# Double-buffering the split probabilities between the softmax and their DMA transpose

A Trainium2 kernel in raw Bass, reviewed for correctness before it was run.

## The reference

~~~python
import numpy as np
import jax
import jax.numpy as jnp
def _softmax(x, axis=-1):
    return jax.nn.softmax(x, axis=axis)
def _gelu(x):
    return jax.nn.gelu(x, approximate=True)
def _silu(x):
    return jax.nn.silu(x)
def _sigmoid(x):
    return jax.nn.sigmoid(x)
def _layernorm(x, axis=-1, eps=1e-05):
    m = jnp.mean(x, axis=axis, keepdims=True)
    v = jnp.var(x, axis=axis, keepdims=True)
    return (x - m) / jnp.sqrt(v + eps)
def _scatter_add(tgt, idx, src, axis=0):
    return tgt.at[idx].add(src)
def _segment_sum(src, seg, n):
    return jax.ops.segment_sum(src, seg, n)
kernel_name = 'mk_adj_preln_d1_adj_r2_1b1718'
def setup_inputs(seed: int=0):
    np.random.seed(seed)
    _w = jnp.asarray
    def _rec_inputs():
        import jax
        import jax.numpy as jnp
        _gk = jax.random.key(seed)
        x = -0.0001538 + 1 * jax.random.normal(jax.random.fold_in(_gk, 1), (128, 128, 384), jnp.float32)
        _a = jax.random.bernoulli(jax.random.fold_in(_gk, 2), 0.125, (128, 128, 128))
        _a = jnp.logical_or(_a, jnp.swapaxes(_a, -1, -2))
        _a = jnp.logical_or(_a, jnp.eye(128, dtype=bool))
        adj = _a
        return (x, adj)
    x, adj = _rec_inputs()
    def _L0_gnn_setup():
        import jax, jax.numpy as jnp
        import numpy as np
        B, S, H = (4, 1024, 384)
        NUM_HEADS = 6
        HEAD_SIZE = H // NUM_HEADS
        NEG = -9000000000000000.0
        def _heads(x):
            b, s, _ = x.shape
            return x.reshape(b, s, NUM_HEADS, HEAD_SIZE).transpose(0, 2, 1, 3)
        key = jax.random.key(seed)
        ks = jax.random.split(key, 10)
        seq_inputs = jax.random.normal(ks[0], (B, S, H), dtype=jnp.float32)
        gm = jax.random.randint(ks[1], (B, S, S), 0, 2) > 0
        graph_mask = gm | jnp.eye(S, dtype=bool)[None]
        sc = 1.0 / np.sqrt(H)
        Wq = jax.random.normal(ks[2], (H, H), dtype=jnp.float32) * sc
        bq = jnp.zeros((H,), dtype=jnp.float32)
        Wk = jax.random.normal(ks[3], (H, H), dtype=jnp.float32) * sc
        bk = jnp.zeros((H,), dtype=jnp.float32)
        Wv = jax.random.normal(ks[4], (H, H), dtype=jnp.float32) * sc
        bv = jnp.zeros((H,), dtype=jnp.float32)
        Wf = jax.random.normal(ks[5], (H, H), dtype=jnp.float32) * sc
        bf = jnp.zeros((H,), dtype=jnp.float32)
        return {'seq_inputs': seq_inputs, 'Wq': Wq, 'bq': bq, 'Wk': Wk, 'bk': bk, 'Wv': Wv, 'bv': bv, 'Wf': Wf, 'bf': bf, 'graph_mask': graph_mask}
    _L0_gnn_all = _L0_gnn_setup()
    _L0_gnn_in = {k: v for k, v in _L0_gnn_all.items() if k in ('Wq', 'bq', 'Wk', 'bk', 'Wv', 'bv', 'Wf', 'bf')}
    del _L0_gnn_all
    return {'x': x, 'adj': adj, 'L0_gnn_Wq': _L0_gnn_in['Wq'], 'L0_gnn_bq': _L0_gnn_in['bq'], 'L0_gnn_Wk': _L0_gnn_in['Wk'], 'L0_gnn_bk': _L0_gnn_in['bk'], 'L0_gnn_Wv': _L0_gnn_in['Wv'], 'L0_gnn_bv': _L0_gnn_in['bv'], 'L0_gnn_Wf': _L0_gnn_in['Wf'], 'L0_gnn_bf': _L0_gnn_in['bf']}
def reference(x, adj, L0_gnn_Wq, L0_gnn_bq, L0_gnn_Wk, L0_gnn_bk, L0_gnn_Wv, L0_gnn_bv, L0_gnn_Wf, L0_gnn_bf):
    import jax
    import jax.numpy as jnp
    def _L0_gnn_ref(seq_inputs, Wq, bq, Wk, bk, Wv, bv, Wf, bf, graph_mask):
        import jax, jax.numpy as jnp
        import numpy as np
        B, S, H = (4, 1024, 384)
        NUM_HEADS = 6
        HEAD_SIZE = H // NUM_HEADS
        NEG = -9000000000000000.0
        def _heads(x):
            b, s, _ = x.shape
            return x.reshape(b, s, NUM_HEADS, HEAD_SIZE).transpose(0, 2, 1, 3)
        q = _heads(seq_inputs @ Wq + bq)
        k = _heads(seq_inputs @ Wk + bk)
        v = _heads(seq_inputs @ Wv + bv)
        scores = jnp.einsum('bhqd,bhkd->bhqk', q, k) / np.sqrt(HEAD_SIZE)
        bias = jnp.where(graph_mask, 0.0, NEG)[:, None]
        probs = jax.nn.softmax(scores + bias, axis=-1)
        ctx = jnp.einsum('bhqk,bhkd->bhqd', probs, v)
        ctx = ctx.transpose(0, 2, 1, 3).reshape(seq_inputs.shape[0], seq_inputs.shape[1], H)
        return ctx @ Wf + bf
    h = jnp.maximum(_layernorm(x, axis=-1), 0.0)
    x = x + _L0_gnn_ref(h, L0_gnn_Wq, L0_gnn_bq, L0_gnn_Wk, L0_gnn_bk, L0_gnn_Wv, L0_gnn_bv, L0_gnn_Wf, L0_gnn_bf, adj)
    return x
_drawn_inputs = setup_inputs
def setup_inputs(seed=0):
    import zlib
    import numpy as np
    out = dict(_drawn_inputs(seed))
    spreads = {'L0_gnn_bq': (0.0, 0.8),
     'L0_gnn_bk': (0.0, 0.8),
     'L0_gnn_bv': (0.0, 0.1),
     'L0_gnn_bf': (0.0, 0.1)}
    factors = {}
    for name, (base, spread) in spreads.items():
        noise = np.random.default_rng([zlib.crc32(name.encode()), seed]).standard_normal(out[name].shape)
        drawn = base * np.exp(spread * noise) if base else spread * noise
        out[name] = jnp.asarray(drawn.astype(out[name].dtype))
    for name, factor in factors.items():
        out[name] = (out[name] * factor).astype(out[name].dtype)
    return out
~~~

## The kernel before

This version passed the check below.

~~~python
from contextlib import ExitStack
import concourse.bass as bass
from concourse import mybir
F32 = mybir.dt.float32
F16 = mybir.dt.float16
I32 = mybir.dt.int32
U8 = mybir.dt.uint8
ALU = mybir.AluOpType
ACT = mybir.ActivationFunctionType
AX = mybir.AxisListType
GRAPHS, NODES, FEAT = 128, 128, 384
HEADS, HEAD = 6, 64
PAIRS = HEADS // 2
KT = FEAT // 128
GROUP = 4
COLS = GROUP * NODES
DUOS = GRAPHS // 2
RING = 4
NEG = -9000000000000000.0
EPS = 1e-5
SCALE = 1.0 / HEAD ** 0.5
LOAD, STATS, NORM, TURN, AHEAD, VALUES = 7, 6, 5, 4, 2, 1
CONTEXT, LATE = 2, 3
EXPONENT = 0x7F800000
TOP = 16.0
TINY = 2.0 ** -100
FIRST, LOOP_END = 4, 56
ENDING, FINAL = DUOS - 2, DUOS - 1
def graph_attention(nc, x, adj, Wq, bq, Wk, bk, Wv, bv, Wf, bf, out):
    ctx = ExitStack()
    with ctx:
        def sb(name, shape, dt=F32):
            return ctx.enter_context(nc.sbuf_tensor(name, shape, dt))
        def ps(name, shape):
            return ctx.enter_context(nc.psum_tensor(name, shape, F32))
        def sem(name):
            return ctx.enter_context(nc.semaphore(name))
        w_raw = {n: sb(f"w_raw_{n}", [128, KT, FEAT]) for n in "qkvf"}
        w_hi = {n: sb(f"w_hi_{n}", [128, KT, FEAT], F16) for n in "qkvf"}
        w_lo = {n: sb(f"w_lo_{n}", [128, KT, FEAT], F16) for n in "qkvf"}
        qk_bias = sb("qk_bias", [128, 2, PAIRS])
        bv_col = sb("bv_col", [128, KT])
        bv_wide = sb("bv_wide", [128, KT, 128])
        bf_rows = sb("bf_rows", [128, FEAT])
        out_bias = sb("out_bias", [128, FEAT])
        largest = sb("largest", [128, 4])
        largest_bias = sb("largest_bias", [128, 2])
        overall = sb("overall", [4, 1])
        bounded = sb("bounded", [4, 1])
        power = sb("power", [4, 1])
        diagonal = sb("diagonal", [4, 4])
        inverse = sb("inverse", [128, 4])
        w_scale = sb("w_scale", [128, 4])
        step_of = sb("step_of", [128, 4])
        unscale = sb("unscale", [128, 2])
        ident = sb("ident", [128, 128])
        ones = sb("ones", [128, 128])
        minus_half = sb("minus_half", [128, 1])
        minus_one = sb("minus_one", [128, 1])
        eps = sb("eps", [128, 1])
        x_in = sb("x_in", [128, RING, 2, FEAT])
        x_res = sb("x_res", [128, RING, 2, FEAT])
        adj_in = sb("adj_in", [128, 2, GROUP, NODES], U8)
        mask = sb("mask", [128, 2, NODES])
        stats = sb("stats", [128, 2, 2, 6])
        moments = sb("moments", [128, 2, 2, 2])
        rstd = sb("rstd", [128, 2, 2, 2])
        shift = sb("shift", [128, 2, 2, 2])
        h = sb("h", [128, 2, KT, 2, NODES])
        h_parts = sb("h_parts", [128, 2, 2, KT * 2 * NODES], F16)
        ht = sb("ht", [128, 2, 2, 2 * KT, 2 * NODES], F16)
        q_hi = sb("q_hi", [128, 2, PAIRS, COLS], F16)
        q_lo = sb("q_lo", [128, 2, PAIRS, COLS], F16)
        k_hi = sb("k_hi", [128, 2, PAIRS, COLS], F16)
        k_lo = sb("k_lo", [128, 2, PAIRS, COLS], F16)
        v_hi = sb("v_hi", [128, RING, 2, FEAT], F16)
        v_lo = sb("v_lo", [128, RING, 2, FEAT], F16)
        s = sb("s", [128, 2, 2, HEADS, NODES])
        neg_max = sb("neg_max", [128, 2, 2, HEADS])
        sums = sb("sums", [128, 2, 2, HEADS])
        inv_sums = sb("inv_sums", [128, 2, 2, HEADS])
        parts = sb("parts", [128, 2, 2, HEADS * NODES], F16)
        pt = sb("pt", [128, 2, 2, 2 * HEADS, NODES], F16)
        ct_hi = sb("ct_hi", [128, 2, PAIRS, NODES], F16)
        ct_lo = sb("ct_lo", [128, 2, PAIRS, NODES], F16)
        y = sb("y", [128, 2, FEAT])
        ps_s = ps("ps_s", [128, 2, 2, 512])
        ps_qk = [ps(f"ps_qk{i}", [128, COLS]) for i in range(2)]
        ps_m = ps("ps_m", [128, 2, 512])
        w_loaded = {n: sem(f"w_loaded_{n}") for n in "qkvf"}
        b_loaded = sem("b_loaded")
        bv_loaded = sem("bv_loaded")
        bf_loaded = sem("bf_loaded")
        w_hi_ready = sem("w_hi_ready")
        w_lo_ready = sem("w_lo_ready")
        scale_step = sem("scale_step")
        largest_ready = sem("largest_ready")
        largest_ps = sem("largest_ps")
        diagonal_ready = sem("diagonal_ready")
        power_ps = sem("power_ps")
        scale_ready = sem("scale_ready")
        unscale_ready = sem("unscale_ready")
        pool_const = sem("pool_const")
        bv_ready = sem("bv_ready")
        ob_ps = sem("ob_ps")
        ob_ready = sem("ob_ready")
        x_loaded = [sem(f"x_loaded{r}") for r in range(RING)]
        xr_loaded = [sem(f"xr_loaded{r}") for r in range(RING)]
        adj_loaded = [sem(f"adj_loaded{p}") for p in range(2)]
        bn_done = sem("bn_done")
        moments_ready = sem("moments_ready")
        rstd_step = sem("rstd_step")
        norm_ready = sem("norm_ready")
        h_ready = sem("h_ready")
        h_hi_ready = sem("h_hi_ready")
        h_lo_ready = sem("h_lo_ready")
        h_turned = [sem(f"h_turned{i}") for i in range(2)]
        qk_ps = sem("qk_ps")
        qk_hi_ready = sem("qk_hi_ready")
        qk_out = sem("qk_out")
        v_ps = sem("v_ps")
        v_hi_ready = sem("v_hi_ready")
        v_ready = sem("v_ready")
        mask_ready = sem("mask_ready")
        scores_ps = sem("scores_ps")
        masked = sem("masked")
        max_ready = sem("max_ready")
        exp_done = sem("exp_done")
        inv_ready = sem("inv_ready")
        probs_ready = sem("probs_ready")
        parts_hi = sem("parts_hi")
        parts_lo = sem("parts_lo")
        turned = [sem(f"turned{i}") for i in range(2)]
        ct_ps = sem("ct_ps")
        ct_hi_ready = sem("ct_hi_ready")
        ct_lo_ready = sem("ct_lo_ready")
        proj_ps = sem("proj_ps")
        xb_ready = sem("xb_ready")
        y_ready = sem("y_ready")
        stored = [sem(f"stored{i}") for i in range(2)]
        def valid(u):
            return not isinstance(u, int) or 0 <= u < DUOS
        def wait(eng, semaphore, value):
            if not isinstance(value, int) or value > 0:
                eng.wait_ge(semaphore, value)
        def slots(eng, slot, weights=lambda t: None):
            for t in range(-LOAD, FIRST):
                weights(t)
                slot(t, t % RING)
            with eng.Fori(FIRST, LOOP_END - RING + 1, RING) as base:
                for i in range(RING):
                    slot(base + i, i)
            for t in range(LOOP_END, DUOS + LATE):
                slot(t, t % RING)
        TILE = [(0, 0), (1, 0), (1, 1), (0, 1), (1, 2), (0, 2)]
        x_rows = x.rearrange("g n f -> n g f")
        out_rows = out.rearrange("g n f -> n g f")
        adj_rows = adj.rearrange("g q k -> q g k")
        block = ctx.enter_context(nc.Block())
        @block.sync
        def _(sp):
            def load_weight(n, w):
                sp.dma_start(w_raw[n][:, :, :], w.rearrange("(k p) n -> p k n", p=128)).then_inc(w_loaded[n], 16)
            def weights(t):
                column = lambda b: b.rearrange("(k p) -> p k", p=128)
                if t == 1 - LOAD:
                    load_weight("q", Wq)
                    load_weight("k", Wk)
                if t == 2 - LOAD:
                    load_weight("v", Wv)
                    load_weight("f", Wf)
                    with nc.allow_non_contiguous_dma(reason="bias vectors, once"):
                        sp.dma_start(bv_col[:, :], column(bv)).then_inc(bv_loaded, 16)
                        for i, b in enumerate((bq, bk)):
                            sp.dma_start(qk_bias[:, i, :], column(b)).then_inc(b_loaded, 16)
                    sp.dma_start(bf_rows[:, :], bf.rearrange("(a n) -> a n", a=1).to_broadcast([128, FEAT])
                                 ).then_inc(bf_loaded, 16)
            def slot(t, k):
                static = isinstance(t, int)
                if valid(t + LOAD):
                    u, r = t + LOAD, (k + LOAD) % RING
                    if static and t < FIRST:
                        wait(sp, h_ready, u - RING + 1)
                    else:
                        wait(sp, h_lo_ready, t + TURN + 1)
                    sp.dma_start(x_in[:, r, :, :], x_rows[:, bass.ds(2 * u, 2), :]).then_inc(x_loaded[r], 16)
                if valid(t - LATE):
                    wait(sp, y_ready, 2 * (t - LATE) + 1)
                    sp.dma_start(out_rows[:, bass.ds(2 * (t - LATE), 1), :].rearrange("n g f -> n (g f)"), y[:, 0, :]
                                 ).then_inc(stored[0], 16)
                if valid(t + TURN):
                    u, b = t + TURN, (k + TURN) % 2
                    if static:
                        wait(sp, h_lo_ready, u + 1)
                        wait(sp, v_ps, 2 * t + 2)
                        wait(sp, qk_ps, 3 * t + 6 if t >= 0 else 0)
                    sp.dma_start_transpose(ht[:, ((k + TURN) % RING) // 2, (k + TURN) % 2, :, :].rearrange("p a (g n) -> p (a g) n", g=2),
                                           h_parts[:, b, :, :].rearrange("p a n -> p (a n)")).then_inc(h_turned[b], 16)
                if valid(t):
                    if not static or t >= FIRST:
                        wait(sp, parts_lo, 2 * t - 1)
                    sp.dma_start(x_res[:, k, :, :], x_rows[:, bass.ds(2 * t, 2), :]).then_inc(xr_loaded[k], 16)
                if valid(t - 1):
                    if static:
                        wait(sp, parts_lo, 2 * t - 1)
                    sp.dma_start_transpose(pt[:, (k - 1) % 2, 0, :, :], parts[:, 0, :, :].rearrange("p a n -> p (a n)")
                                           ).then_inc(turned[0], 16)
                if valid(t - LATE):
                    wait(sp, y_ready, 2 * (t - LATE) + 2)
                    sp.dma_start(out_rows[:, bass.ds(2 * (t - LATE) + 1, 1), :].rearrange("n g f -> n (g f)"), y[:, 1, :]
                                 ).then_inc(stored[1], 16)
                if valid(t - 1):
                    if static:
                        wait(sp, parts_lo, 2 * t)
                    sp.dma_start_transpose(pt[:, (k - 1) % 2, 1, :, :], parts[:, 1, :, :].rearrange("p a n -> p (a n)")
                                           ).then_inc(turned[1], 16)
                if k % 2 == 0 and valid(t + 2) and (not static or t >= -2):
                    at = 1 - k // 2
                    wait(sp, mask_ready, t)
                    sp.dma_start(adj_in[:, at, :, :], adj_rows[:, bass.ds(2 * t + GROUP, GROUP), :]
                                 ).then_inc(adj_loaded[at], 16)
            slots(sp, slot, weights)
            for i in range(2):
                sp.wait_ge(stored[i], 16 * DUOS)
        @block.tensor
        def _(pe):
            mm = nc.tensor.matmul
            def split_product(psum, parts_a, parts_b, inc):
                todo = [(a, b, i) for i in range(KT) for a, b in ((0, 0), (0, 1), (1, 0))]
                for n, (a, b, i) in enumerate(todo):
                    last = mm(psum, parts_a[a](i), parts_b[b](i), start=n == 0, stop=n == len(todo) - 1)
                last.then_inc(*inc)
            def output_bias():
                pe.wait_ge(bv_ready, 1)
                pe.wait_ge(w_loaded["f"], 16)
                for i in range(KT):
                    last = mm(ps_s[:, 0, 0, 0:FEAT], bv_wide[:, i, :], w_raw["f"][:, i, :], start=i == 0, stop=i == KT - 1)
                last.then_inc(ob_ps, 1)
            def weights(t):
                if t == -4:
                    pe.wait_ge(largest_ready, 1)
                    nc.tensor.transpose(ps_s[0:4, 0, 1, 0:128], largest[:, :], ident[:, :]).then_inc(largest_ps, 1)
                if t == -3:
                    pe.wait_ge(diagonal_ready, 1)
                    mm(ps_s[:, 0, 1, 128:132], ones[0:4, :], diagonal[:, :], start=True, stop=True).then_inc(power_ps, 1)
                    output_bias()
            pe.wait_ge(pool_const, 6)
            def slot(t, k):
                static = isinstance(t, int)
                def qk_tile(i):
                    if not valid(t + AHEAD):
                        return
                    tile = 3 * (k % 2) + i
                    wn, pair = "qk"[TILE[tile][0]], TILE[tile][1]
                    group, at = 1 - k // 2, slice(pair * 128, (pair + 1) * 128)
                    if k % 2 == 0 and i == 0:
                        for b in range(2):
                            wait(pe, h_turned[b], 8 * (t + AHEAD) + 16)
                    if static and t == -AHEAD and i < 2:
                        wait(pe, w_lo_ready, 1 + i)
                    wait(pe, qk_out, 3 * (t + AHEAD) + i - 1)
                    split_product(ps_qk[(k + i) % 2].rearrange("p (d n) -> p d n", d=2),
                                  [lambda i: w_hi[wn][:, i, at], lambda i: w_lo[wn][:, i, at]],
                                  [lambda i: ht[:, group, :, i, :], lambda i: ht[:, group, :, KT + i, :]], (qk_ps, 1))
                def values(i):
                    u = t + VALUES
                    if not valid(u):
                        return
                    ku = (k + VALUES) % RING
                    if i == 0:
                        wait(pe, ct_lo_ready, t - 2)
                        if static and u == 0:
                            wait(pe, w_lo_ready, 3)
                    else:
                        wait(pe, y_ready, 2 * (t - LATE) + 1)
                    at = slice(i * NODES, (i + 1) * NODES)
                    split_product(ps_m[:, i, 0:FEAT],
                                  [lambda n: ht[:, ku // 2, ku % 2, n, at], lambda n: ht[:, ku // 2, ku % 2, KT + n, at]],
                                  [lambda n: w_hi["v"][:, n, :], lambda n: w_lo["v"][:, n, :]], (v_ps, 1))
                def projection(i):
                    u = t - LATE
                    if not valid(u):
                        return
                    to = ps_m[:, 1 - i, 0:FEAT]
                    if static and u == FINAL:
                        to = ps_s[:, i, 0, 0:FEAT]
                        wait(pe, ct_lo_ready, u + 1 + i)
                    elif i == 0:
                        wait(pe, ct_lo_ready, u + 1)
                        if static and u == 0:
                            wait(pe, w_lo_ready, 4)
                    elif valid(t + VALUES):
                        wait(pe, v_ready, 2 * (t + VALUES) + 1)
                    split_product(to, [lambda n: ct_hi[:, i, n, :], lambda n: ct_lo[:, i, n, :]],
                                  [lambda n: w_hi["f"][:, n, :], lambda n: w_lo["f"][:, n, :]], (proj_ps, 1))
                def scores(i):
                    if not valid(t):
                        return
                    at = (k % 2) * 2 + i
                    cols = slice(at * NODES, (at + 1) * NODES)
                    wait(pe, masked, 2 * (t - 1) + 1 + i)
                    if i == 0 and k % 2 == 0:
                        wait(pe, qk_out, 3 * t + 6)
                    if static and t == 0 and i == 0:
                        wait(pe, ob_ready, 1)
                        wait(pe, unscale_ready, 3)
                    for pair in range(PAIRS):
                        for n, (a, b) in enumerate(((q_hi, k_hi), (q_hi, k_lo), (q_lo, k_hi))):
                            for odd in range(2):
                                rows = slice(odd * HEAD, (odd + 1) * HEAD)
                                last = mm(ps_s[:, i, odd, pair * NODES:(pair + 1) * NODES], a[rows, k // 2, pair, cols],
                                          b[rows, k // 2, pair, cols], start=n == 0, stop=n == 2)
                    last.then_inc(scores_ps, 1)
                def context(i, u, ku):
                    if not valid(u):
                        return
                    final = static and u == FINAL
                    to = ps_qk[i] if final else ps_m[:, i, :]
                    wait(pe, turned[i], 16 * u + 16)
                    if final:
                        wait(pe, v_ready, 2 * u + 2)
                    elif i == 1:
                        if valid(t + VALUES):
                            wait(pe, v_ready, 2 * (t + VALUES) + 2)
                        else:
                            wait(pe, v_ready, 2 * u + 2)
                            wait(pe, y_ready, 2 * (t - LATE) + 1)
                    else:
                        wait(pe, y_ready, 2 * (t - LATE) + 2)
                    for pair in range(PAIRS):
                        at = slice(pair * NODES, (pair + 1) * NODES)
                        for n, (a, b) in enumerate(((v_hi, 0), (v_lo, 0), (v_hi, HEADS))):
                            for odd in range(2):
                                rows = slice(odd * HEAD, (odd + 1) * HEAD)
                                f = (2 * pair + odd) * HEAD
                                last = mm(to[rows, at], a[:, ku, i, f:f + HEAD],
                                          pt[:, ku % 2, i, b + odd * PAIRS + pair, :], start=n == 0, stop=n == 2)
                    if i == 0 or final:
                        last.then_inc(ct_ps, 1)
                if static and t >= ENDING:
                    scores(0)
                    scores(1)
                if static and t == DUOS + 2:
                    context(0, FINAL, FINAL % RING)
                    projection(0)
                    context(1, FINAL, FINAL % RING)
                    projection(1)
                    return
                qk_tile(0)
                qk_tile(1)
                projection(0)
                values(0)
                qk_tile(2)
                values(1)
                projection(1)
                if not static or t < ENDING:
                    scores(0)
                    scores(1)
                if static and t >= DUOS + 1:
                    return
                context(1, t - CONTEXT, (k - CONTEXT) % RING)
                context(0, t - CONTEXT, (k - CONTEXT) % RING)
            slots(pe, slot, weights)
        @block.scalar
        def _(act):
            activation = nc.scalar.activation
            def upper_weights():
                act.wait_ge(scale_ready, 1)
                for n in "qkvf":
                    i = "qkvf".index(n)
                    activation(w_hi[n][:, :, :], w_raw[n][:, :, :], ACT.Copy, scale=w_scale[:, i:i + 1]
                               ).then_inc(w_hi_ready, 1)
            def weights(t):
                if t == -3:
                    upper_weights()
            def slot(t, k):
                static = isinstance(t, int)
                def qk_upper(i):
                    if not valid(t + AHEAD):
                        return
                    which, pair = TILE[3 * (k % 2) + i]
                    wait(act, qk_ps, 3 * (t + AHEAD) + i + 1)
                    if k % 2 == 0 and i == 0:
                        wait(act, scores_ps, 2 * t)
                    if static and t == -AHEAD and i == 0:
                        wait(act, unscale_ready, 3)
                    activation((q_hi, k_hi)[which][:, 1 - k // 2, pair, :], ps_qk[(k + i) % 2][:, :], ACT.Identity,
                               bias=qk_bias[:, which, pair:pair + 1]).then_inc(qk_hi_ready, 1)
                def v_upper(i):
                    u = t + VALUES
                    if not valid(u):
                        return
                    wait(act, v_ps, 2 * u + 1 + i)
                    wait(act, ct_ps, u - RING + 1)
                    activation(v_hi[:, (k + VALUES) % RING, i, :], ps_m[:, i, 0:FEAT], ACT.Copy).then_inc(v_hi_ready, 1)
                def exponentials(i, odd, u=t - 1, b=(k - 1) % 2):
                    if not valid(u):
                        return
                    if odd == 0:
                        wait(act, max_ready, 2 * u + 1 + i)
                    for hd in range(odd * PAIRS, (odd + 1) * PAIRS):
                        last = activation(s[:, b, i, hd, :], s[:, b, i, hd, :], ACT.Exp,
                                          bias=neg_max[:, b, i, hd:hd + 1], accum_out=sums[:, b, i, hd:hd + 1])
                    if odd == 1:
                        last.then_inc(exp_done, 1)
                def upper_context():
                    u = t - LATE
                    if not valid(u):
                        return
                    if static and u == FINAL:
                        for i in range(2):
                            wait(act, ct_ps, u + 1 + i)
                            wait(act, proj_ps, 2 * u)
                            activation(ct_hi[:, i, :, :].rearrange("p a n -> p (a n)"), ps_qk[i][:, 0:FEAT],
                                       ACT.Copy).then_inc(ct_hi_ready, 1)
                        return
                    wait(act, ct_ps, u + 1)
                    wait(act, proj_ps, 2 * u)
                    activation(ct_hi[:, :, :, :].rearrange("p g a n -> p g (a n)"), ps_m[:, :, 0:FEAT],
                               ACT.Copy).then_inc(ct_hi_ready, 1)
                def upper_probs(i):
                    u = t - 1
                    if not valid(u):
                        return
                    wait(act, probs_ready, 2 * u + 1 + i)
                    wait(act, turned[i], 16 * u)
                    activation(parts[:, i, 0, :], s[:, (k - 1) % 2, i, :, :].rearrange("p h n -> p (h n)"),
                               ACT.Copy).then_inc(parts_hi, 1)
                def norm(i):
                    u, r, b = t + NORM, (k + NORM) % RING, (k + NORM) % 2
                    if not valid(u):
                        return
                    if i == 0:
                        wait(act, norm_ready, u + 1)
                        wait(act, h_lo_ready, u - 1)
                    last = activation(h[:, b, :, i, :], x_in[:, r, i, :].rearrange("p (a n) -> p a n", a=KT), ACT.Relu,
                                      bias=shift[:, b, i, 1:2], scale=rstd[:, b, i, 1:2])
                    if i == 1:
                        last.then_inc(h_ready, 1)
                def upper_h():
                    u, b = t + NORM, (k + NORM) % 2
                    if not valid(u):
                        return
                    wait(act, h_ready, u + 1)
                    wait(act, h_turned[b], 8 * (u - b))
                    activation(h_parts[:, b, 0, :], h[:, b, :, :, :].rearrange("p a g n -> p (a g n)"), ACT.Copy
                               ).then_inc(h_hi_ready, 1)
                if static and t >= ENDING:
                    if t == ENDING:
                        upper_context()
                        exponentials(0, 0)
                        exponentials(0, 1)
                    exponentials(1, 0)
                    exponentials(1, 1)
                    if t > ENDING:
                        upper_context()
                    upper_probs(0)
                    v_upper(0)
                    exponentials(0, 0, t, k % 2)
                    exponentials(0, 1, t, k % 2)
                    v_upper(1)
                    upper_probs(1)
                    return
                upper_context()
                exponentials(0, 0)
                qk_upper(0)
                exponentials(0, 1)
                exponentials(1, 0)
                qk_upper(1)
                exponentials(1, 1)
                v_upper(0)
                upper_probs(0)
                norm(0)
                qk_upper(2)
                upper_probs(1)
                v_upper(1)
                norm(1)
                upper_h()
            slots(act, slot, weights)
        @block.vector
        def _(dve):
            tt = nc.vector.tensor_tensor
            scalar = nc.vector.tensor_scalar
            def low_weights(names):
                for n in names:
                    i = "qkvf".index(n)
                    dve.wait_ge(w_hi_ready, i + 1)
                    nc.vector.scalar_tensor_tensor(out=w_lo[n][:, :, :], in0=w_raw[n][:, :, :],
                                                   scalar=w_scale[:, i:i + 1], in1=w_hi[n][:, :, :],
                                                   op0=ALU.mult, op1=ALU.subtract).then_inc(w_lo_ready, 1)
            def largest_of(n):
                i = "qkvf".index(n)
                dve.wait_ge(w_loaded[n], 16)
                nc.vector.tensor_reduce(largest[:, "qkvf".index(n):"qkvf".index(n) + 1], w_raw[n][:, :, :], AX.XY, ALU.max,
                                        apply_absolute_value=True).then_inc(scale_step, 1)
            def largest_of_bias():
                dve.wait_ge(b_loaded, 32)
                nc.vector.tensor_reduce(largest_bias[:, :], qk_bias[:, :, :], AX.X, ALU.max,
                                        apply_absolute_value=True).then_inc(scale_step, 1)
                dve.wait_ge(scale_step, 5)
                tt(largest[:, 0:2], largest[:, 0:2], largest_bias[:, :], ALU.max).then_inc(largest_ready, 1)
            def common_power():
                dve.wait_ge(largest_ps, 1)
                nc.vector.tensor_reduce(overall[:, :], ps_s[0:4, 0, 1, 0:128], AX.X, ALU.max).then_inc(scale_step, 1)
                dve.wait_ge(scale_step, 6)
                scalar(bounded[:, :], overall[:, :], TINY, None, ALU.max).then_inc(scale_step, 1)
                dve.wait_ge(scale_step, 7)
                scalar(power[:, :].bitcast(I32), bounded[:, :].bitcast(I32), EXPONENT, None, ALU.bitwise_and
                       ).then_inc(scale_step, 1)
                dve.wait_ge(scale_step, 8)
                tt(diagonal[:, :], ident[0:4, 0:4], power[:, :].to_broadcast([4, 4]), ALU.mult
                   ).then_inc(diagonal_ready, 1)
            def scales():
                dve.wait_ge(power_ps, 1)
                nc.vector.reciprocal(inverse[:, :], ps_s[:, 0, 1, 128:132]).then_inc(scale_step, 1)
                dve.wait_ge(scale_step, 9)
                scalar(w_scale[:, :], inverse[:, :], TOP, None, ALU.mult).then_inc(scale_ready, 1)
                scalar(step_of[:, :], ps_s[:, 0, 1, 128:132], 1.0 / TOP, None, ALU.mult).then_inc(scale_step, 1)
                dve.wait_ge(scale_ready, 1)
                tt(qk_bias[:, :, :], qk_bias[:, :, :], w_scale[:, 0:2].unsqueeze(2).to_broadcast([128, 2, PAIRS]),
                   ALU.mult).then_inc(unscale_ready, 1)
                dve.wait_ge(scale_step, 10)
                scalar(unscale[:, 0:1], step_of[:, 0:1], step_of[:, 1:2], SCALE, ALU.mult, ALU.mult
                       ).then_inc(unscale_ready, 1)
                tt(unscale[:, 1:2], step_of[:, 2:3], step_of[:, 3:4], ALU.mult).then_inc(unscale_ready, 1)
            def output_bias():
                dve.wait_ge(ob_ps, 1)
                dve.wait_ge(bf_loaded, 16)
                tt(out_bias[:, :], ps_s[:, 0, 0, 0:FEAT], bf_rows[:, :], ALU.add).then_inc(ob_ready, 1)
            def weights(t):
                if t == -5:
                    largest_of("q")
                    largest_of("k")
                if t == -4:
                    largest_of("v")
                    largest_of("f")
                    largest_of_bias()
                    common_power()
                    scales()
                if t == -3:
                    low_weights("qk")
                    output_bias()
                if t == -1:
                    low_weights("vf")
            def slot(t, k):
                static = isinstance(t, int)
                def residual(i):
                    u = t - LATE
                    if not valid(u):
                        return
                    wait(dve, proj_ps, 2 * u + 1 + i)
                    if i == 0:
                        wait(dve, xb_ready, u + 1)
                    wait(dve, stored[i], 16 * u)
                    of = ps_s[:, i, 0, 0:FEAT] if static and u == FINAL else ps_m[:, 1 - i, 0:FEAT]
                    nc.vector.scalar_tensor_tensor(out=y[:, i, :], in0=of, scalar=unscale[:, 1:2],
                                                   in1=x_res[:, (k - LATE) % RING, i, :], op0=ALU.mult, op1=ALU.add
                                                   ).then_inc(y_ready, 1)
                def qk_lower(i):
                    if not valid(t + AHEAD):
                        return
                    which, pair = TILE[3 * (k % 2) + i]
                    wait(dve, qk_hi_ready, 3 * (t + AHEAD) + i + 1)
                    upper = (q_hi, k_hi)[which][:, 1 - k // 2, pair, :]
                    lower = (q_lo, k_lo)[which][:, 1 - k // 2, pair, :]
                    nc.vector.scalar_tensor_tensor(out=lower, in0=ps_qk[(k + i) % 2][:, :],
                                                   scalar=qk_bias[:, which, pair:pair + 1], in1=upper,
                                                   op0=ALU.add, op1=ALU.subtract).then_inc(qk_out, 1)
                def reciprocals(i, u=t - 1, b=(k - 1) % 2):
                    if not valid(u):
                        return
                    wait(dve, exp_done, 2 * u + 1 + i)
                    nc.vector.reciprocal(inv_sums[:, b, i, :], sums[:, b, i, :]).then_inc(inv_ready, 1)
                def masked_scores(i, u, b):
                    if not valid(u):
                        return
                    wait(dve, scores_ps, 2 * u + 1 + i)
                    wait(dve, mask_ready, u + 1)
                    wait(dve, parts_lo, 2 * u - 3 + i)
                    nc.vector.scalar_tensor_tensor(
                        out=s[:, b, i, :, :], in0=ps_s[:, i, :, 0:PAIRS * NODES], scalar=unscale[:, 0:1],
                        in1=mask[:, i:i + 1, :].to_broadcast([128, HEADS, NODES]),
                        op0=ALU.mult, op1=ALU.add).then_inc(masked, 1)
                def maxima(i, u, b):
                    if not valid(u):
                        return
                    wait(dve, masked, 2 * u + 1 + i)
                    nc.vector.tensor_reduce(neg_max[:, b, i, :], s[:, b, i, :, :], AX.X, ALU.max,
                                            negate=True).then_inc(max_ready, 1)
                def spread():
                    u = t + STATS
                    if not valid(u):
                        return
                    r = (k + STATS) % RING
                    wait(dve, x_loaded[r], 4 * (u - r) + 16)
                    wait(dve, norm_ready, u - 1)
                    for i in range(2):
                        nc.vector.bn_stats(stats[:, r % 2, i, :], x_in[:, r, i, :]).then_inc(bn_done, 1)
                def spread_done():
                    if valid(t + STATS):
                        wait(dve, bn_done, 2 * (t + STATS) + 2)
                def mean_and_variance():
                    if not valid(t + STATS):
                        return
                    b = (k + STATS) % 2
                    for i in range(2):
                        nc.vector.bn_aggr(moments[:, b, i, :], stats[:, b, i, :]).then_inc(moments_ready, 1)
                def lower_context():
                    u = t - LATE
                    if not valid(u):
                        return
                    if static and u == FINAL:
                        for i in range(2):
                            wait(dve, ct_hi_ready, u + 1 + i)
                            tt(ct_lo[:, i, :, :].rearrange("p a n -> p (a n)"), ps_qk[i][:, 0:FEAT],
                               ct_hi[:, i, :, :].rearrange("p a n -> p (a n)"), ALU.subtract).then_inc(ct_lo_ready, 1)
                        return
                    wait(dve, ct_hi_ready, u + 1)
                    tt(ct_lo[:, :, :, :].rearrange("p g a n -> p g (a n)"), ps_m[:, :, 0:FEAT],
                       ct_hi[:, :, :, :].rearrange("p g a n -> p g (a n)"), ALU.subtract).then_inc(ct_lo_ready, 1)
                def lower_probs(i):
                    u = t - 1
                    if not valid(u):
                        return
                    wait(dve, parts_hi, 2 * u + 1 + i)
                    tt(parts[:, i, 1, :], s[:, (k - 1) % 2, i, :, :].rearrange("p h n -> p (h n)"), parts[:, i, 0, :],
                       ALU.subtract).then_inc(parts_lo, 1)
                def lower_v(i):
                    u = t + VALUES
                    if not valid(u):
                        return
                    wait(dve, v_hi_ready, 2 * u + 1 + i)
                    tt(v_lo[:, (k + VALUES) % RING, i, :], ps_m[:, i, 0:FEAT], v_hi[:, (k + VALUES) % RING, i, :],
                       ALU.subtract).then_inc(v_ready, 1)
                now, last = k % 2, (k - 1) % 2
                if static and t >= ENDING:
                    if t == ENDING:
                        masked_scores(1, t - 1, last)
                        maxima(1, t - 1, last)
                        lower_context()
                        reciprocals(0)
                        masked_scores(0, t, now)
                        maxima(0, t, now)
                        residual(0)
                        reciprocals(1)
                    else:
                        reciprocals(1)
                        lower_context()
                        masked_scores(0, t, now)
                        maxima(0, t, now)
                        residual(0)
                    lower_v(0)
                    masked_scores(1, t, now)
                    lower_probs(0)
                    maxima(1, t, now)
                    lower_v(1)
                    reciprocals(0, t, now)
                    residual(1)
                    lower_probs(1)
                    return
                masked_scores(1, t - 1, last)
                lower_context()
                maxima(1, t - 1, last)
                qk_lower(0)
                reciprocals(0)
                spread()
                spread_done()
                residual(0)
                mean_and_variance()
                qk_lower(1)
                reciprocals(1)
                lower_v(0)
                lower_probs(0)
                qk_lower(2)
                lower_probs(1)
                lower_v(1)
                residual(1)
                masked_scores(0, t, now)
                maxima(0, t, now)
            slots(dve, slot, weights)
        @block.gpsimd
        def _(pool):
            nc.gpsimd.memset(ident[:, :], 0.0).then_inc(pool_const, 1)
            nc.gpsimd.memset(ones[:, :], 1.0).then_inc(pool_const, 1)
            nc.gpsimd.memset(minus_half[:, :], -0.5).then_inc(pool_const, 1)
            nc.gpsimd.memset(minus_one[:, :], -1.0).then_inc(pool_const, 1)
            nc.gpsimd.memset(eps[:, :], EPS).then_inc(pool_const, 1)
            pool.wait_ge(pool_const, 5)
            nc.gpsimd.affine_select(out=ident[:, :], in_=ident[:, :], compare_op=ALU.not_equal, fill=1.0, base=0,
                                    pattern=[[-1, 128]], channel_multiplier=1).then_inc(pool_const, 1)
            pool.wait_ge(pool_const, 6)
            def weights(t):
                if t == -4:
                    pool.wait_ge(bv_loaded, 16)
                    nc.gpsimd.tensor_copy(bv_wide[:, :, :], bv_col[:, :].unsqueeze(2).to_broadcast([128, KT, 128])
                                          ).then_inc(bv_ready, 1)
            def slot(t, k):
                static = isinstance(t, int)
                def factors():
                    u, b = t + STATS, (k + STATS) % 2
                    if not valid(u):
                        return
                    wait(pool, h_ready, u - 1)
                    wait(pool, moments_ready, 2 * u + 2)
                    nc.gpsimd.tensor_tensor(rstd[:, b, :, 0:1], moments[:, b, :, 1:2],
                                            eps[:, :].unsqueeze(1).to_broadcast([128, 2, 1]), ALU.add
                                            ).then_inc(rstd_step, 1)
                    nc.gpsimd.tensor_tensor(shift[:, b, :, 0:1], moments[:, b, :, 0:1],
                                            minus_one[:, :].unsqueeze(1).to_broadcast([128, 2, 1]), ALU.mult
                                            ).then_inc(rstd_step, 1)
                    wait(pool, rstd_step, 3 * u + 2)
                    nc.gpsimd.tensor_tensor(rstd[:, b, :, 1:2], rstd[:, b, :, 0:1],
                                            minus_half[:, :].unsqueeze(1).to_broadcast([128, 2, 1]), ALU.pow
                                            ).then_inc(rstd_step, 1)
                    wait(pool, rstd_step, 3 * u + 3)
                    nc.gpsimd.tensor_tensor(shift[:, b, :, 1:2], shift[:, b, :, 0:1], rstd[:, b, :, 1:2], ALU.mult
                                            ).then_inc(norm_ready, 1)
                def wait_for_mask():
                    if valid(t):
                        if k % 2 == 0:
                            wait(pool, adj_loaded[k // 2], 4 * (t - k) + 16)
                        wait(pool, masked, 2 * t)
                def mask_of():
                    if not valid(t):
                        return
                    nc.gpsimd.tensor_scalar(mask[:, :, :], adj_in[:, k // 2, 2 * (k % 2):2 * (k % 2) + 2, :], -NEG, NEG,
                                            ALU.mult, ALU.add).then_inc(mask_ready, 1)
                def lower_h(u, b):
                    if not valid(u):
                        return
                    wait(pool, h_hi_ready, u + 1)
                    nc.gpsimd.tensor_tensor(h_parts[:, b, 1, :], h[:, b, :, :, :].rearrange("p a g n -> p (a g n)"),
                                            h_parts[:, b, 0, :], ALU.subtract).then_inc(h_lo_ready, 1)
                def biased_x():
                    u, r = t - 1, (k - 1) % RING
                    if not valid(u):
                        return
                    if static and u == 0:
                        pool.wait_ge(ob_ready, 1)
                    wait(pool, xr_loaded[r], 4 * (u - r) + 16)
                    nc.gpsimd.tensor_tensor(x_res[:, r, :, :], x_res[:, r, :, :],
                                            out_bias[:, :].unsqueeze(1).to_broadcast([128, 2, FEAT]), ALU.add
                                            ).then_inc(xb_ready, 1)
                def normalised(i):
                    u, b = t - 1, (k - 1) % 2
                    if not valid(u):
                        return
                    wait(pool, inv_ready, 2 * u + 1 + i)
                    nc.gpsimd.tensor_tensor(s[:, b, i, :, :], s[:, b, i, :, :],
                                            inv_sums[:, b, i, :].unsqueeze(2).to_broadcast([128, HEADS, NODES]),
                                            ALU.mult).then_inc(probs_ready, 1)
                if static and t < -1:
                    lower_h(t + TURN + 1, (k + TURN + 1) % 2)
                if static and t >= ENDING:
                    wait_for_mask()
                    mask_of()
                    normalised(0)
                    normalised(1)
                    biased_x()
                    return
                biased_x()
                if not static or t >= 0:
                    lower_h(t + TURN, (k + TURN) % 2)
                wait_for_mask()
                normalised(0)
                mask_of()
                normalised(1)
                factors()
            slots(pool, slot, weights)
_INS = ["x", "adj"] + [f"L0_gnn_{n}" for n in ("Wq", "bq", "Wk", "bk", "Wv", "bv", "Wf", "bf")]
def kernel(**inputs):
    import numpy as _np
    import concourse.bacc as _bacc
    from concourse import mybir as _mybir
    from concourse.bass_utils import run_bass_kernel_spmd as _run
    nc = _bacc.Bacc("TRN2", target_bir_lowering=False, num_devices=1)
    arrays, args = {}, []
    for name in _INS:
        a = _np.ascontiguousarray(inputs[name])
        arrays[f"in_{name}"] = a
        args.append(nc.dram_tensor(f"in_{name}", a.shape, _mybir.dt.from_np(a.dtype), kind="ExternalInput").ap())
    shape = inputs["x"].shape
    args.append(nc.dram_tensor("out_0", shape, _mybir.dt.float32, kind="ExternalOutput").ap())
    graph_attention(nc, *args)
    r = _run(nc, [arrays], core_ids=[0])
    return r.results[0]["out_0"]
~~~

## The change

The fp16 high and low halves of the probabilities in `parts` get a second copy, chosen by the parity of the duo. ScalarE may then write the high half of one duo while the transpose of the previous duo still reads the other copy. The wait in `upper_probs` is loosened by one duo to match, which takes the latency of the transpose off ScalarE's path.

~~~diff
--- before.py
+++ after.py
@@ -78,9 +78,9 @@
         s = sb("s", [128, 2, 2, HEADS, NODES])
         neg_max = sb("neg_max", [128, 2, 2, HEADS])
         sums = sb("sums", [128, 2, 2, HEADS])
         inv_sums = sb("inv_sums", [128, 2, 2, HEADS])
-        parts = sb("parts", [128, 2, 2, HEADS * NODES], F16)
+        parts = sb("parts", [128, 2, 2, 2, HEADS * NODES], F16)
         pt = sb("pt", [128, 2, 2, 2 * HEADS, NODES], F16)
         ct_hi = sb("ct_hi", [128, 2, PAIRS, NODES], F16)
         ct_lo = sb("ct_lo", [128, 2, PAIRS, NODES], F16)
         y = sb("y", [128, 2, FEAT])
@@ -202,18 +202,18 @@
                     sp.dma_start(x_res[:, k, :, :], x_rows[:, bass.ds(2 * t, 2), :]).then_inc(xr_loaded[k], 16)
                 if valid(t - 1):
                     if static:
                         wait(sp, parts_lo, 2 * t - 1)
-                    sp.dma_start_transpose(pt[:, (k - 1) % 2, 0, :, :], parts[:, 0, :, :].rearrange("p a n -> p (a n)")
+                    sp.dma_start_transpose(pt[:, (k - 1) % 2, 0, :, :], parts[:, (k - 1) % 2, 0, :, :].rearrange("p a n -> p (a n)")
                                            ).then_inc(turned[0], 16)
                 if valid(t - LATE):
                     wait(sp, y_ready, 2 * (t - LATE) + 2)
                     sp.dma_start(out_rows[:, bass.ds(2 * (t - LATE) + 1, 1), :].rearrange("n g f -> n (g f)"), y[:, 1, :]
                                  ).then_inc(stored[1], 16)
                 if valid(t - 1):
                     if static:
                         wait(sp, parts_lo, 2 * t)
-                    sp.dma_start_transpose(pt[:, (k - 1) % 2, 1, :, :], parts[:, 1, :, :].rearrange("p a n -> p (a n)")
+                    sp.dma_start_transpose(pt[:, (k - 1) % 2, 1, :, :], parts[:, (k - 1) % 2, 1, :, :].rearrange("p a n -> p (a n)")
                                            ).then_inc(turned[1], 16)
                 if k % 2 == 0 and valid(t + 2) and (not static or t >= -2):
                     at = 1 - k // 2
                     wait(sp, mask_ready, t)
@@ -422,10 +422,10 @@
                     u = t - 1
                     if not valid(u):
                         return
                     wait(act, probs_ready, 2 * u + 1 + i)
-                    wait(act, turned[i], 16 * u)
-                    activation(parts[:, i, 0, :], s[:, (k - 1) % 2, i, :, :].rearrange("p h n -> p (h n)"),
+                    wait(act, turned[i], 16 * (u - 1))
+                    activation(parts[:, (k - 1) % 2, i, 0, :], s[:, (k - 1) % 2, i, :, :].rearrange("p h n -> p (h n)"),
                                ACT.Copy).then_inc(parts_hi, 1)
                 def norm(i):
                     u, r, b = t + NORM, (k + NORM) % RING, (k + NORM) % 2
                     if not valid(u):
@@ -622,9 +622,10 @@
                     u = t - 1
                     if not valid(u):
                         return
                     wait(dve, parts_hi, 2 * u + 1 + i)
-                    tt(parts[:, i, 1, :], s[:, (k - 1) % 2, i, :, :].rearrange("p h n -> p (h n)"), parts[:, i, 0, :],
+                    tt(parts[:, (k - 1) % 2, i, 1, :], s[:, (k - 1) % 2, i, :, :].rearrange("p h n -> p (h n)"),
+                       parts[:, (k - 1) % 2, i, 0, :],
                        ALU.subtract).then_inc(parts_lo, 1)
                 def lower_v(i):
                     u = t + VALUES
                     if not valid(u):
~~~

## The check

The check is the build for the chip, then a run in the instruction-level simulator with its race detector on. The run must end, and the outputs must be finite and agree with the reference within bounds. The ways it can end:

A. it passes
B. a data race: two accesses to the same memory (SBUF, PSUM or DRAM) that nothing orders, a PSUM bank conflict among them
C. a semaphore race: a wait that different increments can meet, or an increment or clear that is not ordered with a wait and can change what the wait sees
D. deadlock or hang: instructions wait on each other for ever, whether the build finds the cycle, the simulator stops, or the run times out
E. NaN or inf turns up in an output or on the way
F. wrong values: finite, but they differ from the reference by more than the check allows
G. a read of memory that was never written or still holds another tile's data, or an access out of bounds
H. the build refuses the kernel: no space, an operand or instruction that the hardware rules do not allow, or a check of the builder such as low-precision accumulation
I. the chip stops the program with an error

## The review, before the run

**Space and shapes.** `parts` grows from 6144 to 12288 bytes per partition. The sum over all SBUF tensors is about 174 KB, below the roughly 208 KiB usable. Each transpose source `parts[:, (k - 1) % 2, i, :, :]` is still a contiguous run of 1536 fp16 elements. Writers and readers all use parity `(k - 1) % 2`, and k equals t mod 4 in the loop too. Safe.

**`parts`, high half.** ScalarE writes copy u%2 after `wait(act, turned[i], 16 * (u - 1))`. The last transpose of that copy was duo u-2, and u-1 completed transposes make 16*(u-1), so the number is right. DVE's read of the high half for u-2 precedes that transpose through `parts_lo`. ScalarE has also passed `ct_ps` >= t-2 in `upper_context`. That follows context(u-2) on PE, which waited for the same count.

**`parts`, low half.** DVE waits for `parts_hi` of the same duo and so inherits ScalarE's wait. SP sees both halves through `parts_lo`, or in the loop through the x_res wait `2*t - 1` and through `y_ready`, whose residual(1) follows lower_probs(1). Safe.

**`pt`.** Transpose u overwrites what context(u-2) read. That context ends PE's slot t-1, with t = u+1. SP waits for `y_ready` of slot t, which comes after projection(0) of slot t on PE. Still ordered. `s` is guarded by `parts_lo, 2 * u - 3 + i`, unchanged. No PSUM bank is touched.

**`turned[i]`: the doubtful place.** One semaphore per i collects the +16 of every duo's transpose. Before the change, `wait(act, turned[i], 16 * u)` stood ahead of `parts_hi`, `parts_lo` and the issue of transpose u. Transpose u-1 had therefore fully landed before u started, and only one was in flight per semaphore. Now the chain only demands that u-2 has landed.

With numbers: upper_probs for u = 1 waits for `16 * 0`, which the helper skips. SP issues transpose 0 in its slot 1, and transpose 1 in its slot 2 after `parts_lo` >= 3. PE's context for duo 0 comes at the end of slot 2, with `wait(pe, turned[i], 16 * u + 16)`, that is 16. Both transposes may be adding to `turned[i]` by then, so 16 can be made of parts of each.

In steady state, context(t-2) waits for 16*(t-1) while transpose t-1 may already be running.

Another path to order transposes u-1 and u:
- SP's `y_ready` in slot t leads to projection(0) or projection(1) of slot t on PE. Both stand before the context calls of that slot, so they only cover context(t-3) = u-2.
- `ct_ps` in `upper_context` and `v_upper` reaches context(t-3) too.
- `h_lo_ready`, `v_ps`, `qk_ps`, `xb_ready` and `mask_ready` reach no later transpose than u-2 either.

No path closes it. The shared SP queue does not help: the Trainium skill's DMA page says completion is not FIFO per issuing engine, and asks for one semaphore per in-flight slot.

The rest of the kernel keeps that rule, except `b_loaded`, which takes two loads and is waited for at their total of 32. `h_parts` has two copies and `h_turned[b]` is split by parity, with `8 * (u - b)` as the wait. `x_loaded` has one semaphore per ring slot. `stored[i]` is drained before the next y. Only `turned` now has two transposes outstanding. It needed a second index by duo parity, with both waits recounted.

**Deadlock.** The changed wait is weaker than the old one and no count rises, so no new cycle appears.

**Numerics.** Values and precision are unchanged if the order holds. With FIFO-like timing the numbers would come out right, so the detector is the likely reporter. The remaining doubt is whether it treats transposes of one queue as ordered.

Least trust: `wait(pe, turned[i], 16 * u + 16)` against transposes u and u+1 of the same i.

A 0.17, B 0.07, C 0.70, D 0.01, E 0.01, F 0.01, G 0.01, H 0.01, I 0.01

Forecast: C

## The result

The version failed with a semaphore race.

~~~text
SemaphoreRace: SP (I-108) increments semaphore 155:turned1 from 16 to 32 and is not ordered after PE (I-799)'s wait for it >= 16, which can be met by SP (I-97) (incremented it to 16) and also by this update: on hardware the wait may pass after either.
~~~

## The repair

A later version passed the same check. Against the failing version:

~~~diff
--- before.py
+++ after.py
@@ -130,7 +130,7 @@
         probs_ready = sem("probs_ready")
         parts_hi = sem("parts_hi")
         parts_lo = sem("parts_lo")
-        turned = [sem(f"turned{i}") for i in range(2)]
+        turned = [[sem(f"turned{b}{i}") for i in range(2)] for b in range(2)]
         ct_ps = sem("ct_ps")
         ct_hi_ready = sem("ct_hi_ready")
         ct_lo_ready = sem("ct_lo_ready")
@@ -204,7 +204,7 @@
                     if static:
                         wait(sp, parts_lo, 2 * t - 1)
                     sp.dma_start_transpose(pt[:, (k - 1) % 2, 0, :, :], parts[:, (k - 1) % 2, 0, :, :].rearrange("p a n -> p (a n)")
-                                           ).then_inc(turned[0], 16)
+                                           ).then_inc(turned[(k - 1) % 2][0], 16)
                 if valid(t - LATE):
                     wait(sp, y_ready, 2 * (t - LATE) + 2)
                     sp.dma_start(out_rows[:, bass.ds(2 * (t - LATE) + 1, 1), :].rearrange("n g f -> n (g f)"), y[:, 1, :]
@@ -213,7 +213,7 @@
                     if static:
                         wait(sp, parts_lo, 2 * t)
                     sp.dma_start_transpose(pt[:, (k - 1) % 2, 1, :, :], parts[:, (k - 1) % 2, 1, :, :].rearrange("p a n -> p (a n)")
-                                           ).then_inc(turned[1], 16)
+                                           ).then_inc(turned[(k - 1) % 2][1], 16)
                 if k % 2 == 0 and valid(t + 2) and (not static or t >= -2):
                     at = 1 - k // 2
                     wait(sp, mask_ready, t)
@@ -316,7 +316,7 @@
                         return
                     final = static and u == FINAL
                     to = ps_qk[i] if final else ps_m[:, i, :]
-                    wait(pe, turned[i], 16 * u + 16)
+                    wait(pe, turned[ku % 2][i], 8 * (u - ku % 2) + 16)
                     if final:
                         wait(pe, v_ready, 2 * u + 2)
                     elif i == 1:
@@ -423,7 +423,8 @@
                     if not valid(u):
                         return
                     wait(act, probs_ready, 2 * u + 1 + i)
-                    wait(act, turned[i], 16 * (u - 1))
+                    b = (k - 1) % 2
+                    wait(act, turned[b][i], 8 * (u - b))
                     activation(parts[:, (k - 1) % 2, i, 0, :], s[:, (k - 1) % 2, i, :, :].rearrange("p h n -> p (h n)"),
                                ACT.Copy).then_inc(parts_hi, 1)
                 def norm(i):
~~~

## Why

**The fault.** The change gives `parts` two copies and loosens ScalarE's wait from `wait(act, turned[i], 16 * u)` to `wait(act, turned[i], 16 * (u - 1))`. The completion semaphores stay as they were. `turned[0]` and `turned[1]` are split by graph within a duo, not by duo parity. The old wait did more than protect the single copy of `parts`. It was also the only thing that kept two transposes from being in flight on one semaphore.

Before the change, `upper_probs` for duo 1 waited for 16, which only duo 0's transpose could supply. From there `parts_hi` led to `lower_probs`, `parts_lo` and SP's transpose of duo 1. That transpose therefore started after the first had completed, and a count of 16 meant duo 0.

**The reported pair.** SP raises `turned[1]` by 16 for each duo, so the step from 16 to 32 (I-108) is duo 1's transpose, issued in slot t = 2. I-97 is duo 0's, issued in slot t = 1. PE waits on this semaphore with `wait(pe, turned[i], 16 * u + 16)`, which is 16 only for duo 0. That wait stands in slot 2, in `context(1, t - CONTEXT, (k - CONTEXT) % RING)`.

After the change, ScalarE's wait for duo 1 has value 0, and the helper drops it. The waits that lead to I-108 then reach no later on PE than these points:

- SP's `wait(sp, parts_lo, 2 * t)` asks for 4, the end of `lower_probs(1)` in DVE's slot 2.
- ScalarE's slot 2 ahead of `upper_probs(1)` needs `qk_ps` 15 and `v_ps` 7, from `qk_tile(2)` and `values(0)` of PE's slot 2.
- SP's own waits on `v_ps` 6 and `qk_ps` 12 are met by PE's slot 1.

All of these stand before the context calls of PE's slot 2. Nothing orders I-108 after the wait, and nothing orders it after the completion of I-97. Either increment can meet the wait, which is what the message says. `turned1` fits the code order too, since PE calls `context(1, …)` before `context(0, …)`.

**The same flaw on ScalarE.** For duo 2, ScalarE waits for 16 to know that copy 0 of `parts` is free, and that count alone does not say whether transpose 0 or parts of transposes 0 and 1 made it. The message does not name this wait.

**The repair.** `turned = [[sem(f"turned{b}{i}") for i in range(2)] for b in range(2)]` gives each parity its own pair of semaphores, and both `then_inc` lines select by `(k - 1) % 2`. On one semaphore, consecutive increments are now two duos apart.

ScalarE's `wait(act, turned[b][i], 8 * (u - b))` counts 16 for each of the (u - b) / 2 earlier duos of that parity. It stands ahead of `parts_hi`, `parts_lo` and the next transpose of that parity, so a semaphore has at most one transpose outstanding.

PE's `8 * (u - ku % 2) + 16` adds the duo's own transpose. For duo 0 it is 16, and for duo 63 it is 8 * 62 + 16 = 512, which is 32 increments of 16.

This is a cure. Each count again stands for one set of completed transposes, and adjacent duos may still overlap. The line `b = (k - 1) % 2` only names the index. The double-buffered `parts` and its indices are untouched, so the second copy and its indices were not at fault.

**Not settled.** The run does not show whether the simulated outputs were wrong, or whether more reports would have followed. Putting `16 * u` back would also restore the order at the cost of the overlap; with the two-copy `parts` this is not run.

## On a chip

It could do harm. The Trainium skill's page "DMA: Bandwidth & Descriptors" says a later DMA's early engine completions can fill the count for an earlier one on a shared semaphore, and reports stale partitions on trn2 from this. Here PE could multiply by a `pt` that has not fully landed, or ScalarE could overwrite a `parts` copy still being read; this kernel was not run on a chip.

## The review in hindsight

The forecast was right. The deciding step was to ask what `wait(act, turned[i], 16 * u)` had ordered besides `parts`: "Transpose u-1 had therefore fully landed before u started, and only one was in flight per semaphore." The review then put numbers on duos 0 and 1, searched the other waits for a path, and named the remedy that was later applied.

There is one real flaw. The paragraph on the high half of `parts` says of `16 * (u - 1)` that "the number is right", and the low half is closed as "Safe". Both rest on the very semaphore found ambiguous further down. The support offered, `ct_ps`, goes through PE's context, which waits on the same `turned`. By its count alone, the wait for 16 for duo 2 could be met by parts of transposes 0 and 1, so the review's argument did not prove copy 0 free. The later remark "with both waits recounted" hints at this, but the verdict on `parts` was never withdrawn.

The example also quotes `parts_lo` >= 3 for transpose 1. That holds for graph 0; the reported graph 1 needs 4.

## What to carry to other kernels

When a second copy of a buffer lets a wait be loosened, list everything the old wait ordered, including the spacing of increments on a semaphore. If two DMAs can now be in flight on one semaphore, a count short of their sum no longer says which of them has landed. Give each in-flight slot its own semaphore, then recount every wait on it, on the consumer's side and on the side that reuses the buffer. Until that is done, do not call a buffer safe on the strength of that semaphore.
